# A change to a kernel

A Trainium2 kernel in raw Bass. Each change is traced through the code before it is run; then its result is given, and at the end why.

## The inputs

From the reference program:

~~~python
kernel_name = 'mk_adaln_d2_jaxref_r8_f8a209'
~~~

The reference program's inputs, by name, type and shape:

~~~text
L0_attn_x: float32 [16, 512, 128]
L0_attn_W_q: float32 [128, 128]
L0_attn_W_k: float32 [128, 128]
L0_attn_W_v: float32 [128, 128]
L0_attn_W_o: float32 [128, 128]
L0_attn_W_down_kv: float32 [128, 32]
L0_attn_W_up_k: float32 [32, 128]
L0_attn_W_up_v: float32 [32, 128]
L0_ffn_router_w: float32 [8, 128]
L0_ffn_router_b: float32 [8]
L0_ffn_lang_w: float32 [4, 128]
L0_ffn_lang_b: float32 [4]
L0_ffn_w1: float32 [8, 128, 512]
L0_ffn_b1: float32 [8, 512]
L0_ffn_w2: float32 [8, 512, 128]
L0_ffn_b2: float32 [8, 128]
L0_c: float32 [16, 128]
L0_wmod: float32 [128, 768]
L1_attn_w_qkv: float32 [128, 384]
L1_attn_w_out: float32 [128, 128]
L1_ffn_router_w: float32 [128, 8]
L1_ffn_router_b: float32 [8]
L1_ffn_w1: float32 [8, 128, 1024]
L1_ffn_b1: float32 [8, 1024]
L1_ffn_w2: float32 [8, 512, 128]
L1_ffn_b2: float32 [8, 128]
L1_c: float32 [16, 128]
L1_wmod: float32 [128, 768]
~~~

## The kernel

This version passes the check below. Parts that the changes do not touch are left out, as marked.

~~~python
from contextlib import ExitStack
import numpy as np
import concourse.bass as bass
from concourse import mybir
F32 = mybir.dt.float32
BF16 = mybir.dt.bfloat16
ALU = mybir.AluOpType
ACT = mybir.ActivationFunctionType
AX = mybir.AxisListType
P = 128
NB, S, D = 16, 512, 128
NH, HD = 16, 8
# ... lines 13 to 26 left out
def constants():
# ... lines 28 to 32 left out
    rows = np.stack([q_behind, q_before, k_behind, k_before]).astype(np.float32)
# ... lines 34 to 36 left out
    ident = np.eye(P, dtype=np.float32)
# ... lines 38 to 42 left out
    head = (np.arange(P)[:, None] // HD % 4 == np.arange(4)[None, :]).astype(np.float32)
# ... lines 44 to 51 left out
    def sem(name):
        taken.append(nc.alloc_semaphore(name=prefix + name))
        return taken[-1]
# ... lines 55 to 59 left out
def modulation(nc, cT, wmod, cols, gates, shifts):
    with ExitStack() as ctx:
        sb = lambda n, s, d=F32: ctx.enter_context(nc.sbuf_tensor(n, s, d))
        sem = semaphores_of(nc, ctx, "mo_")
# ... lines 64 to 74 left out
        loaded, expd, dve, mm_cols, mm_gates, stored = (sem("mod_" + n) for n in
# ... lines 76 to 134 left out
def decayed_attention(nc, x, xo, cols, gates, w_q, w_k, w_v, w_o, w_down, w_up_k, w_up_v, k_rows, k_late, k_ident):
    with ExitStack() as ctx:
        sb = lambda n, s, d=F32: ctx.enter_context(nc.sbuf_tensor(n, s, d))
        ps = lambda n, s: ctx.enter_context(nc.psum_tensor(n, s, F32))
        sem = semaphores_of(nc, ctx, "da_")
        ident = sb("ident", [P, P])
        identb = sb("identb", [P, P], BF16)
        late = sb("late", [P, 2 * S - P])
        rows = sb("rows", [P, 4, S])
# ... lines 144 to 183 left out
        pmisc = ps("pmisc", [P, S])
        const_in = sem("const_in")
        turned = sem("turned")
        cleared = sem("cleared")
# ... lines 188 to 205 left out
        misc_full = sem("misc_full")
        misc_free = sem("misc_free")
# ... lines 208 to 217 left out
        recip = sem("recip")
        otok_ready = sem("otok_ready")
        oT_ready = sem("oT_ready")
        gated = sem("gated")
        xout_ready = sem("xout_ready")
# ... lines 223 to 258 left out
        with nc.Block() as block:
# ... lines 260 to 265 left out
                def hold(s, v):
                    sp.wait_ge(s, v)
                    sp.sem_inc(tick["sp"], 1)
# ... lines 269 to 318 left out
                def hold(s, v):
                    pe.wait_ge(s, v)
                    pe.sem_inc(tick["pe"], 1)
# ... lines 322 to 496 left out
            def _(act):
                def hold(s, v):
                    act.wait_ge(s, v)
                    act.sem_inc(tick["act"], 1)
                def normalise(p, par):
# ... lines 502 to 504 left out
                    for c in range(NC):
                        last = nc.scalar.activation(xn[:, c, :], xin[par][:, c, :], ACT.Identity,
                                                    bias=nmr[:, c:c + 1], scale=rstd[:, c:c + 1])
                    last.then_inc(xn_ready, 1)
                def modulate(p, par, n):
                    hold(misc_full, n + 1)
                    nc.scalar.activation(hT[:], pmisc[:], ACT.Identity, bias=mcol[par][:, 0:1],
                                         scale=mcol[par][:, 1:2]).then_inc(misc_free, 1)
# ... lines 513 to 553 left out
                nc.scalar.activation(wq_turned[:].rearrange("p (d h) -> p d h", d=HD),
                                     wq[:].rearrange("p (h d) -> p d h", d=HD), ACT.Copy).then_inc(turned, 1)
                nc.scalar.activation(wup_turned[:].rearrange("p (d h) -> p d h", d=HD),
                                     wup[:, 0, :].rearrange("p (h d) -> p d h", d=HD), ACT.Copy).then_inc(turned, 1)
                def after(s_from, value, s_to):
                    hold(s_from, value)
                    act.sem_inc(s_to, 1)
# ... lines 561 to 571 left out
                def values(b, par, n):
                    hold(misc_full, n + 1)
                    nc.scalar.activation(vx[par][:, :, :, 0:HD], pmisc[:].rearrange("p (c h d) -> p c h d", c=NC, h=NH),
                                         ACT.Copy).then_inc(misc_free, 1)
# ... lines 576 to 632 left out
            def _(dve):
                def hold(s, v):
                    dve.wait_ge(s, v)
                    dve.sem_inc(tick["dve"], 1)
                for par in range(2):
                    nc.vector.memset(vx[par][:, :, :, HD:HD + 1], 1.0).then_inc(cleared, 1)
                    nc.vector.memset(vx[par][:, :, :, HD + 1:], 0.0)
                    nc.vector.memset(stack_kb[par][0:KMAX, :, :], 0.0)
                    nc.vector.memset(stack_kb[par][KMAX:P, :, :], 1.0).then_inc(cleared, 1)
                    nc.vector.memset(stack_ka[par][0:KMAX, :, :], 0.0)
                    nc.vector.memset(stack_ka[par][KMAX:P, :, :], 1.0).then_inc(cleared, 1)
                nc.vector.memset(half[:], -0.5)
                nc.vector.memset(pot[:], 0.0).then_inc(cleared, 1)
                dve.wait_ge(const_in, 160)
                def statistics(p, par, nth):
# ... lines 648 to 658 left out
                    nc.vector.tensor_scalar(mv[:, :, 1], mv[:, :, 1], LN_EPS, None, ALU.add).then_inc(stats, 1)
                def shift(p):
                    hold(rstd_ready, p + 1)
                    nc.vector.scalar_tensor_tensor(out=nmr[:], in0=mv[:, :, 0], scalar=-1.0, in1=rstd[:],
                                                   op0=ALU.mult, op1=ALU.mult).then_inc(nmr_ready, 1)
                def decay(p, which, n):
# ... lines 665 to 670 left out
                    nc.vector.tensor_tensor(full[:, 1, :], pmisc[:], rows[:, 2 * which + 1, :], ALU.mult)\
                        .then_inc(misc_free, 1)
# ... lines 673 to 684 left out
                def split_maxima(unit, u):
# ... lines 686 to 688 left out
                    nc.vector.tensor_scalar(cpart[:, par, :, 0, :], c, -1.0, None, ALU.mult).then_inc(csplit, 1)
                    hold(csplit, 4 * unit + 1)
                    nc.vector.scalar_tensor_tensor(out=crest[:], in0=c, scalar=-1.0, in1=cpart[:, par, :, 0, :],
                                                   op0=ALU.mult, op1=ALU.subtract).then_inc(csplit, 1)
# ... lines 693 to 697 left out
                def normalise_heads(unit, u, n):
# ... lines 699 to 702 left out
                    nc.vector.reciprocal(rsum[:], t[:, :, :, HD]).then_inc(recip, 1)
                    hold(recip, unit + 1)
                    nc.vector.tensor_tensor(otok[:, :, 32 * u:32 * u + 32].rearrange("p c (j d) -> p c j d", j=4),
                                            t[:, :, :, 0:HD],
                                            rsum[:].unsqueeze(3).to_broadcast([P, NC, 4, HD]),
                                            ALU.mult).then_inc(misc_free, 1)
                    hold(misc_free, n + 1)
                    dve.sem_inc(otok_ready, 1)
# ... lines 711 to 713 left out
                def add_residual(b, par, nth, n):
                    hold(misc_full, n + 1)
                    hold(res_in[par], 32 * (nth + 1))
                    nc.vector.tensor_tensor(xout, pmisc[:].rearrange("p (c d) -> p c d", c=NC),
                                            gate[par][:].unsqueeze(1).to_broadcast([P, NC, D]), ALU.mult)\
                        .then_inc(misc_free, 1)
                    hold(misc_free, n + 1)
                    nc.vector.tensor_tensor(xout, xout, xres[par][:], ALU.add).then_inc(xout_ready, 1)
# ... lines 722 to 771 left out
            def _(pool):
                def hold(s, v):
                    pool.wait_ge(s, v)
                    pool.sem_inc(tick["pool"], 1)
# ... lines 776 to 797 left out
                pool.wait_ge(cleared, 7)
# ... lines 799 to 823 left out
                                remainder(b + 2, 1)
                            if f == 15:
                                low(b + 2, 1)
# ... lines 827 to 832 stand in the diff
    def __init__(self, eng, sem, tick):
        self.eng, self.sem, self.tick, self.base, self.count = eng, sem, tick, 0, 0
    def start(self, base):
# ... lines 836 to 841 left out
def pairs(eng, body, n):
    body(0)
    with eng.Fori(1, n) as i:
        body(eng.snap(i))
def later(i):
    return not isinstance(i, int) or i > 0
def route(nc, name, x, shifts, w_router, biases, k_ident, k_prefix, k_iota, k_base, k_row, xs, pos_out, weight_out, cnt_out,
          top):
    nl = w_router.shape[1]
    with ExitStack() as ctx:
        sb = lambda n, s, d=F32: ctx.enter_context(nc.sbuf_tensor(f"{name}_{n}", s, d))
        ps = lambda n, s: ctx.enter_context(nc.psum_tensor(f"{name}_{n}", s, F32))
        sem = semaphores_of(nc, ctx, name + "_")
        U32 = mybir.dt.uint32
        ident = sb("ident", [P, P])
        before = sb("before", [P, P])
        ones = sb("ones", [P, P])
        wr = sb("wr", [P, nl])
        bias = sb("bias", [P, nl])
# ... lines 861 to 881 left out
        both = sb("both", [P, NC, NE])
# ... lines 883 to 893 left out
        const_in, cleared, x_in, x_used, h_ready, hT_full, hT_ready, log_full, exp_in, exp_out, hot_ready, pre_full, \
            pos_ready, stats, rstd_ready, chain_s, tail_ready, cnt_saved = (
                sem(n) for n in ("const_in", "cleared", "x_in", "x_used", "h_ready", "hT_full", "hT_ready",
# ... lines 897 to 904 left out
        with nc.Block() as block:
            @block.sync
            def _(sp):
                def hold(s, v):
                    sp.wait_ge(s, v)
                    sp.sem_inc(tick["sp"], 1)
# ... lines 911 to 916 left out
                for bvec in biases:
                    n = bvec.shape[0]
                    sp.dma_start(bias[:, o:o + n], bvec.unsqueeze(0).to_broadcast([P, n])).then_inc(const_in, 16)
                    o += n
                sp.wait_ge(cleared, 1)
# ... lines 922 to 924 left out
                with sp.Fori(0, NB) as b:
# ... lines 926 to 928 left out
                    sp.dma_start(shift[:], shifts[b].unsqueeze(0).to_broadcast([P, 2, D])).then_inc(x_in, 16)
# ... lines 930 to 932 left out
                sp.wait_ge(zeroed, 16 * (NE * TILE // P))
            @block.tensor
            def _(pe):
                def hold(s, v):
                    pe.wait_ge(s, v)
                    pe.sem_inc(tick["pe"], 1)
                pe.wait_ge(const_in, 16 * (6 + len(biases)))
                pe.wait_ge(cleared, 1)
# ... lines 941 to 964 left out
            def _(act):
                def hold(s, v):
                    act.wait_ge(s, v)
                    act.sem_inc(tick["act"], 1)
                with act.Fori(0, NB) as b:
                    b = act.snap(b)
                    hold(hT_full, b + 1)
                    nc.scalar.activation(hT[:], ph[:], ACT.Copy).then_inc(hT_ready, 1)
# ... lines 973 to 978 left out
            def _(dve):
                def hold(s, v):
                    dve.wait_ge(s, v)
                    dve.sem_inc(tick["dve"], 1)
# ... lines 983 to 986 left out
                nc.vector.memset(half[:], -0.5).then_inc(cleared, 1)
# ... lines 988 to 1000 left out
                def batch(b, i, par):
# ... lines 1002 to 1009 left out
                    nc.vector.tensor_scalar(mv[:, :, 1], mv[:, :, 1], LN_EPS, None, ALU.add).then_inc(stats, 1)
# ... lines 1011 to 1072 left out
                def pair(i):
                    for par in range(2):
                        batch(2 * i + par, i, par)
                        assert chain.count == CHAIN, (chain.count, CHAIN)
# ... lines 1077 to 1084 left out
            def _(pool):
                def hold(s, v):
                    pool.wait_ge(s, v)
                    pool.sem_inc(tick["pool"], 1)
                pool.wait_ge(cleared, 1)
# ... lines 1090 to 1113 left out
                pool.wait_ge(zeroed2, 16 * NE * (TILE // P))
# ... lines 1115 to 1121 left out
def experts(nc, name, xs, ys, cnt, w1, b1T, w2, b2, k_ident, k_tiles, glu, top):
    NT = top * NB * S // TILE + NE
    NJ = HID // P
    with ExitStack() as ctx:
        sb = lambda n, s, d=F32: ctx.enter_context(nc.sbuf_tensor(f"{name}_{n}", s, d))
        ps = lambda n, s: ctx.enter_context(nc.psum_tensor(f"{name}_{n}", s, F32))
        sem = semaphores_of(nc, ctx, name + "_")
        I32 = mybir.dt.int32
        ident = sb("ident", [P, P])
        ids = sb("ids", [1, NT])
        cn = sb("cn", [1, NE])
        cni = sb("cni", [1, NE], I32)
        cnt_t = sb("cnt_t", [1, NE])
        cum = sb("cum", [1, NE])
        hit = sb("hit", [1, 2, NE, NT])
        who = sb("who", [1, NT])
# ... lines 1138 to 1148 stand in the diff
        ysb = [sb(f"ysb{i}", [P, 2, D]) for i in range(2)]
        pT = ps("pT", [P, 2, TILE])
        phid = [ps(f"phid{j}", [P, 2, TILE]) for j in range(NJ)]
        py = [ps(f"py{i}", [P, 512]) for i in range(2)]
# ... lines 1153 to 1159 stand in the diff
        with nc.Block() as block:
            @block.sync
            def _(sp):
                def hold(s, v):
                    sp.wait_ge(s, v)
                    sp.sem_inc(tick["sp"], 1)
                sp.dma_start(ident[:], k_ident).then_inc(const_in, 16)
# ... lines 1167 to 1177 stand in the diff
                        sp.dma_start(xt[par][:], xs[bass.ds(row, TILE), :].rearrange("(c p) d -> p c d", p=P))\
                            .then_inc(loaded[par], 16)
                        sp.dma_start(w1s[par][:], w1[ex]).then_inc(loaded[par], 16)
                        sp.dma_start(b1s[par][:], b1T[ex]).then_inc(loaded[par], 16)
                        sp.dma_start(w2s[par][:], w2[ex].rearrange("(j p) d -> p j d", p=P)).then_inc(loaded[par], 16)
                        sp.dma_start(b2s[par][:], b2[ex].unsqueeze(0).to_broadcast([P, D])).then_inc(loaded[par], 16)
            @block.tensor
            def _(pe):
                def hold(s, v):
                    pe.wait_ge(s, v)
# ... lines 1188 to 1246 stand in the diff
                    dve.wait_ge(s, v)
                    dve.sem_inc(tick["dve"], 1)
                chain = Chain(dve, chain_s, tick["dve"])
                chain.start(0)
                dve.wait_ge(const_in, 48)
                tiles_before(nc, chain, cn, cni, cnt_t, cum)
                for e in range(NE):
                    nc.vector.tensor_scalar(hit[:, 0, e, :], ids[:], cum[:, e:e + 1], None, ALU.is_ge)
                    last = nc.vector.tensor_scalar(hit[:, 1, e, :], ids[:], cum[:, e:e + 1], cnt_t[:, e:e + 1], ALU.is_ge,
                                                   ALU.mult)
                chain(last)
                nc.vector.tensor_reduce(who[:], hit[:, 0].rearrange("p e t -> p t e"), AX.X, ALU.add)
                chain(nc.vector.tensor_reduce(first[:], hit[:, 1].rearrange("p e t -> p t e"), AX.X, ALU.add))
                chain(nc.vector.tensor_tensor(rowf[:], ids[:], first[:], ALU.subtract))
                chain(nc.vector.tensor_scalar(rowf[:], rowf[:], float(TILE), None, ALU.mult))
                chain(nc.vector.scalar_tensor_tensor(out=rowf[:], in0=who[:], scalar=float(REGION), in1=rowf[:],
# ... lines 1263 to 1291 stand in the diff
                    pool.wait_ge(s, v)
                    pool.sem_inc(tick["pool"], 1)
                pool.wait_ge(planned, 1)
                with pool.Fori(0, NT // 2) as i:
# ... lines 1296 to 1302 stand in the diff
                    pool.wait_ge(stored[par], 16 * (NT // 2))
def combine(nc, name, x, xo, ys, pos_in, weight_in, cnt, gates, k_iota, k_base, top):
    with ExitStack() as ctx:
        sb = lambda n, s, d=F32: ctx.enter_context(nc.sbuf_tensor(f"{name}_{n}", s, d))
        sem = semaphores_of(nc, ctx, name + "_")
# ... lines 1308 to 1319 left out
        add = sb("add", [P, NC, top])
# ... lines 1321 to 1325 left out
        loaded, pos_in_s, gathered, stored = ([sem(f"{n}{i}") for i in range(2)]
# ... lines 1327 to 1329 left out
        LOADS = 16 * (2 + (top == 2))
        with nc.Block() as block:
            @block.sync
            def _(sp):
                def hold(s, v):
                    sp.wait_ge(s, v)
                    sp.sem_inc(tick["sp"], 1)
                sp.dma_start(iota[:], k_iota.unsqueeze(0).to_broadcast([P, NC, NE])).then_inc(const_in, 16)
                sp.dma_start(base[:], k_base.unsqueeze(0).to_broadcast([P, NE])).then_inc(const_in, 16)
                sp.dma_start(cn[:], cnt[0].unsqueeze(0).to_broadcast([P, NE])).then_inc(const_in, 16)
                sp.sem_inc(done, 2)
                with sp.Fori(0, NB // 2) as i:
                    i = sp.snap(i)
                    for par in range(2):
# ... lines 1344 to 1346 left out
                        sp.dma_start(xin[par][:], x[b].rearrange("(c p) d -> p c d", p=P)).then_inc(loaded[par], 16)
                        sp.dma_start(gate[par][:], gates[b].unsqueeze(0).to_broadcast([P, D])).then_inc(loaded[par], 16)
                        if top == 2:
                            sp.dma_start(wts[par][:], weight_in[b]).then_inc(loaded[par], 16)
            @block.gpsimd
            def _(pool):
                def hold(s, v):
                    pool.wait_ge(s, v)
                    pool.sem_inc(tick["pool"], 1)
# ... lines 1356 to 1366 left out
            def _(dve):
                def hold(s, v):
                    dve.wait_ge(s, v)
                    dve.sem_inc(tick["dve"], 1)
                chain = Chain(dve, chain_s, tick["dve"])
                for par in range(2):
                    dve.sem_inc(stored[par], 16)
# ... lines 1374 to 1381 left out
                with dve.Fori(0, NB // 2) as i:
                    i = dve.snap(i)
                    for par in range(2):
# ... lines 1385 to 1417 left out
                        nc.vector.tensor_tensor(out[par][:], out[par][:], xin[par][:], ALU.add).then_inc(done, 1)
            @block.scalar
            def _(act):
                def hold(s, v):
                    act.wait_ge(s, v)
                    act.sem_inc(tick["act"], 1)
                with act.Fori(0, NB // 2) as i:
                    i = act.snap(i)
                    for par in range(2):
                        hold(done, 2 * i + par + 3)
                        act.dma_start(xo[2 * i + par].rearrange("(c p) d -> p c d", p=P), out[par][:])\
                            .then_inc(stored[par], 16)
                for par in range(2):
                    act.wait_ge(stored[par], 16 * (NB // 2 + 1))
WIN = 32
# ... lines 1433 to 1436 left out
def window_attention(nc, x, xo, cols, gates, w_qkv, w_out, k_ident, k_head, k_band):
    with ExitStack() as ctx:
        sb = lambda n, s, d=F32: ctx.enter_context(nc.sbuf_tensor("wa_" + n, s, d))
        ps = lambda n, s: ctx.enter_context(nc.psum_tensor("wa_" + n, s, F32))
        sem = semaphores_of(nc, ctx, "wa_")
        ident = sb("ident", [P, P])
        head = sb("head", [P, 4])
        band = sb("band", [P, 2, BPU, 2 * WIN])
# ... lines 1445 to 1451 left out
        stat = sb("stat", [P, NC, 6])
        mv = sb("mv", [P, NC, 2])
        rstd = sb("rstd", [P, NC])
# ... lines 1455 to 1460 stand in the diff
        s = [sb(f"s{i}", [P, BPU, 2 * WIN]) for i in range(4)]
        mx = [sb(f"mx{i}", [P, BPU]) for i in range(4)]
        sm = sb("sm", [P, 2, 4, BPU])
        pT = [sb(f"pT{i}", [P, 4, P]) for i in range(2)]
# ... lines 1465 to 1467 left out
        psc = [ps(f"psc{i}", [P, BPU, 2 * WIN]) for i in range(4)]
        ptr = ps("ptr", [P, 4, P])
        pov = ps("pov", [P, 4, 4, 2, 4 * HD])
# ... lines 1471 to 1480 stand in the diff
        tick = {e: sem("tick_" + e) for e in ("pe", "dve", "act", "pool", "sp")}
        ORDER = ["T2p", "WOp", "h", "q", "k", "v0", "v1"]
        PRO = ["h", "q", "k", "v0", "v1"]
        class Body:
            def __init__(self, b, half, par, at, prev=True, nxt=True):
                self.b, self.half, self.par, self.at, self.prev, self.nxt = b, half, par, at, prev, nxt
                self.uses = [n for n in ORDER if (prev or n not in ("T2p", "WOp")) and (nxt or n in ("T2p", "WOp"))]
# ... lines 1488 to 1501 left out
        with nc.Block() as block:
            @block.sync
            def _(sp):
                def hold(s_, v):
                    sp.wait_ge(s_, v)
                    sp.sem_inc(tick["sp"], 1)
# ... lines 1508 to 1510 left out
                def load(p, par):
                    if not isinstance(p, int) or p >= 2:
                        hold(ht_ready, p - 1)
                    sp.dma_start(xin[par][:], x[p].rearrange("(c p) d -> p c d", p=P)).then_inc(loaded[par], 16)
                    sp.dma_start(mcol[par][:], cols[p]).then_inc(loaded[par], 16)
                def load_residual(p, par):
# ... lines 1517 to 1519 left out
                    sp.dma_start(gate[par][:], gates[p].unsqueeze(0).to_broadcast([P, D])).then_inc(kept[par], 16)
                def store(b, par):
                    hold(xout_ready, b + 1)
                    sp.dma_start(xo[b].rearrange("(c p) d -> p c d", p=P), xout[par][:]).then_inc(stored[par], 16)
# ... lines 1524 to 1536 left out
                for par in range(2):
                    sp.wait_ge(stored[par], 16 * (NB // 2))
            @block.tensor
            def _(pe):
                def hold(s_, v):
                    pe.wait_ge(s_, v)
                    pe.sem_inc(tick["pe"], 1)
# ... lines 1544 to 1546 left out
                def four(src, n):
# ... lines 1548 to 1550 left out
                    last.then_inc(misc_full, 1)
# ... lines 1552 to 1554 left out
                def project(p, which, n):
# ... lines 1556 to 1558 left out
                    nc.tensor.matmul(pmisc[:], wqkv[:, which * D:(which + 1) * D], hT[:, WIN:], start=True, stop=True)\
                        .then_inc(misc_full, 1)
                def values(q, n):
                    misc(n)
                    for m in range(4):
                        for w in range(2):
                            o = WIN * (2 * (4 * q + m) + w)
                            last = nc.tensor.matmul(pmisc[64 * w:64 * w + 64, m * D:(m + 1) * D], hT[:, o:o + 2 * WIN],
                                                    wqkv[:, 2 * D:3 * D], start=True, stop=True, skip_group_check=True)
                    last.then_inc(misc_full, 1)
                def scores(b, par, u):
                    n = UNITS * b + u
# ... lines 1571 to 1576 stand in the diff
                        blk = BPU * h2 + i
                        last = nc.tensor.matmul(psc[g][:, i, :], qm[par][:, blk, 4 * g:4 * g + 4].rearrange("p j q -> p (j q)"),
                                                kT[par][:, WIN * blk:WIN * blk + 2 * WIN], start=True, stop=True,
                                                skip_group_check=True)
                    last.then_inc(scored, 1)
                def turn_p(b, u):
                    n = UNITS * b + u
                    hold(exped, n + 1)
                    if not isinstance(n, int) or n >= 1:
                        hold(pT_ready, n)
                    for m in range(4):
                        last = nc.tensor.transpose(ptr[:, m, :], s[u % 4][:, 2 * m:2 * m + 2, :]
                                                   .rearrange("p b k -> p (b k)"), ident[:])
                    last.then_inc(turned, 1)
                def weigh(b, par, u):
# ... lines 1592 to 1600 left out
                    last.then_inc(weighed, 1)
                def project_out(b, n):
# ... lines 1603 to 1607 left out
                    last.then_inc(misc_full, 1)
                pe.wait_ge(const_in, 80)
                pe.wait_ge(cleared, 2)
# ... lines 1611 to 1651 left out
            def _(act):
                def hold(s_, v):
                    act.wait_ge(s_, v)
                    act.sem_inc(tick["act"], 1)
                def after(s_from, value, s_to):
                    hold(s_from, value)
                    act.sem_inc(s_to, 1)
                def normalise(p, par):
                    hold(nmr_ready, p + 1)
                    if not isinstance(p, int) or p >= 1:
                        hold(ht_ready, p)
                    for c in range(NC):
                        last = nc.scalar.activation(xn[:, c, :], xin[par][:, c, :], ACT.Identity,
                                                    bias=nmr[:, c:c + 1], scale=rstd[:, c:c + 1])
                    last.then_inc(xn_ready, 1)
                def modulate(p, par, n):
                    hold(misc_full, n + 1)
                    nc.scalar.activation(hT[:, WIN:], pmisc[:], ACT.Identity, bias=mcol[par][:, 0:1],
                                         scale=mcol[par][:, 1:2]).then_inc(misc_free, 1)
                    after(misc_free, n + 1, ht_ready)
# ... lines 1672 to 1688 stand in the diff
                        hold(misc_full, at + q + 1)
                        for w in range(2):
                            rows = slice(64 * w, 64 * w + 64)
                            last = nc.scalar.activation(vw[par][rows, 4 * q:4 * q + 4, w, :],
                                                        pmisc[rows].rearrange("p (m d) -> p m d", m=4), ACT.Copy)
                        last.then_inc(misc_free, 1)
                    after(misc_free, at + 2, kv_ready)
# ... lines 1696 to 1698 left out
                def keep_turned(b, u):
# ... lines 1700 to 1703 left out
                    nc.scalar.activation(pT[u % 2][:], ptr[:], ACT.Copy).then_inc(pT_ready, 1)
                act.wait_ge(const_in, 80)
                act.wait_ge(cleared, 2)
# ... lines 1707 to 1731 left out
                keep(oT[:], pmisc[:], at)
                after(misc_free, at + 1, oT_ready)
            @block.vector
            def _(dve):
                def hold(s_, v):
                    dve.wait_ge(s_, v)
                    dve.sem_inc(tick["dve"], 1)
                nc.vector.memset(half[:], -0.5)
                nc.vector.memset(hT[:, 0:WIN], 0.0)
                for par in range(2):
                    nc.vector.memset(kT[par][:, 0:WIN], 0.0)
# ... lines 1743 to 1748 stand in the diff
                        hold(xn_ready, p)
                    for c in range(NC):
                        last = nc.vector.bn_stats(stat[:, c, :], xin[par][:, c, :])
                    last.then_inc(stats, 1)
# ... lines 1753 to 1755 left out
                    last.then_inc(stats, 1)
                    hold(stats, 3 * p + 2)
                    nc.vector.tensor_scalar(mv[:, :, 1], mv[:, :, 1], LN_EPS, None, ALU.add).then_inc(stats, 1)
                def shift(p):
# ... lines 1760 to 1765 stand in the diff
                    if not isinstance(n, int) or n >= 4:
                        hold(turned, n - 3)
                        hold(summed, n - 3)
                    nc.vector.scalar_tensor_tensor(out=s[u % 4][:], in0=psc[u % 4][:], scalar=1.0 / float(np.sqrt(HD)),
                                                   in1=band[:, u // 4], op0=ALU.mult, op1=ALU.add).then_inc(masked, 1)
                    hold(masked, n + 1)
                    nc.vector.tensor_reduce(mx[u % 4][:], s[u % 4][:], AX.X, ALU.max)\
                        .then_inc(gated, 1)
                def total(b, u):
                    n = UNITS * b + u
                    hold(exped, n + 1)
                    if u % 4 == 0 and (not isinstance(b, int) or b >= 1):
                        hold(unpacked, 2 * b + u // 4 - 1)
                    nc.vector.tensor_reduce(sm[:, u // 4, u % 4, :], s[u % 4][:], AX.X, ALU.add).then_inc(summed, 1)
                def unpack(b, h2):
                    n = 2 * b + h2
                    hold(summed, 4 * n + 4)
                    nc.vector.reciprocal(sm[:, h2], sm[:, h2]).then_inc(recip, 1)
# ... lines 1784 to 1797 left out
                    last.then_inc(unpacked, 1)
                    if h2 == 1:
                        hold(unpacked, n + 1)
                        dve.sem_inc(otok_ready, 1)
                def residual(b, par, nth, n):
                    hold(misc_full, n + 1)
                    hold(kept[par], 32 * nth + 32)
                    if not isinstance(nth, int) or nth >= 1:
                        hold(stored[par], 16 * nth)
                    nc.vector.tensor_tensor(xout[par][:], pmisc[:].rearrange("p (c d) -> p c d", c=NC),
                                            gate[par][:].unsqueeze(1).to_broadcast([P, NC, D]), ALU.mult)\
                        .then_inc(misc_free, 1)
                    hold(misc_free, n + 1)
# ... lines 1811 to 1822 stand in the diff
                            mask(b + 1, v - UNITS)
                        total(b, u)
                        if u == 0 and k.prev:
# ... lines 1826 to 1830 left out
                        if u == 0 and k.nxt:
# ... lines 1832 to 1837 left out
            def _(pool):
                def hold(s_, v):
                    pool.wait_ge(s_, v)
                    pool.sem_inc(tick["pool"], 1)
# ... lines 1842 to 1849 left out
                nc.gpsimd.memset(qm[1][:], 0.0).then_inc(cleared, 1)
                pool.wait_ge(cleared, 2)
# ... lines 1852 to 1917 left out
~~~

## The check

Each version is built for the chip and then run in the instruction-level simulator with its race detector on. The run must end, and the outputs must be finite and agree with the reference within bounds. A version can fail by a data race, a semaphore race, a deadlock, NaN or inf, wrong values, a read of memory that it has not written, or a refusal by the build. The simulator fills memory that was never written with NaN and refuses most reads of bytes that still belong to an earlier tile.

## Change 1, to the kernel above

~~~diff
--- before.py
+++ after.py
@@ -827,6 +827,7 @@
                 batches(pool, body)
 TILE = 256
 NE = 8
+DEEP = 4
 HID = 512
 REGION = NB * S + TILE
 class Chain:
@@ -1138,11 +1139,11 @@
         first = sb("first", [1, NT])
         rowf = sb("rowf", [1, NT])
         plan = sb("plan", [1, 2, NT], I32)
-        xt = [sb(f"xt{i}", [P, 2, D]) for i in range(2)]
-        w1s = [sb(f"w1s{i}", [P, HID * (2 if glu else 1)]) for i in range(2)]
-        w2s = [sb(f"w2s{i}", [P, NJ, D]) for i in range(2)]
-        b1s = [sb(f"b1s{i}", [P, NJ * (2 if glu else 1)]) for i in range(2)]
-        b2s = [sb(f"b2s{i}", [P, D]) for i in range(2)]
+        xt = [sb(f"xt{i}", [P, 2, D]) for i in range(DEEP)]
+        w1s = [sb(f"w1s{i}", [P, HID * (2 if glu else 1)]) for i in range(DEEP)]
+        w2s = [sb(f"w2s{i}", [P, NJ, D]) for i in range(DEEP)]
+        b1s = [sb(f"b1s{i}", [P, NJ * (2 if glu else 1)]) for i in range(DEEP)]
+        b2s = [sb(f"b2s{i}", [P, D]) for i in range(DEEP)]
         xT = [sb(f"xT{i}", [P, TILE]) for i in range(2)]
         act_out = [sb(f"act_out{i}", [P, NJ, TILE]) for i in range(2)]
         sig = [sb(f"sig{i}", [P, NJ, TILE]) for i in range(2)] if glu else None
@@ -1153,7 +1154,7 @@
         const_in, planned, chain_s, turned, xT_ready, hidden, sig_ready, act_ready, y_full, y_ready = (
             sem(n) for n in ("const_in", "planned", "chain", "turned", "xT_ready", "hidden", "sig_ready",
                              "act_ready", "y_full", "y_ready"))
-        loaded = [sem(f"loaded{i}") for i in range(2)]
+        loaded = [sem(f"loaded{i}") for i in range(DEEP)]
         stored = [sem(f"stored{i}") for i in range(2)]
         tick = {e: sem("tick_" + e) for e in ("pe", "dve", "act", "pool", "sp")}
         LOADS = 16 * 5
@@ -1167,11 +1168,11 @@
                 sp.dma_start(ids[:], k_tiles[0:NT].unsqueeze(0)).then_inc(const_in, 16)
                 sp.dma_start(cn[:], cnt).then_inc(const_in, 16)
                 sp.wait_ge(planned, 1)
-                sp.sem_inc(y_ready, 2)
-                with sp.Fori(0, NT // 2) as i:
+                sp.sem_inc(y_ready, DEEP)
+                with sp.Fori(0, NT // DEEP) as i:
                     i = sp.snap(i)
-                    for par in range(2):
-                        t = 2 * i + par
+                    for par in range(DEEP):
+                        t = DEEP * i + par
                         row = sp.value_load(plan[0:1, 0, bass.ds(t, 1)], min_val=0, max_val=(NE + 1) * REGION - TILE)
                         ex = sp.value_load(plan[0:1, 1, bass.ds(t, 1)], min_val=0, max_val=NE - 1)
                         hold(y_ready, t + 1)
@@ -1188,59 +1189,64 @@
                     pe.sem_inc(tick["pe"], 1)
                 pe.wait_ge(const_in, 48)
                 pe.sem_inc(act_ready, NJ * 2)
-                def turn(i, t, par):
-                    hold(loaded[par], LOADS * (i + 1))
-                    if par == 0:
-                        for c in range(2):
-                            last = nc.tensor.transpose(pT[:, par, c * P:(c + 1) * P], xt[par][:, c, :], ident[:])
-                    else:
-                        hold(xT_ready, t)
-                        for c in range(2):
-                            last = nc.tensor.transpose(pT[:, par, c * P:(c + 1) * P], xt[par][:, c, :], ident[:])
+                def turn(i, t, q):
+                    hold(loaded[q % DEEP], LOADS * (i + q // DEEP + 1))
+                    for c in range(2):
+                        last = nc.tensor.transpose(pT[:, q % 2, c * P:(c + 1) * P], xt[q % DEEP][:, c, :], ident[:])
                     last.then_inc(turned, 1)
-                def up(t, par):
+                def up(t, q):
                     hold(xT_ready, t + 1)
+                    w = w1s[q % DEEP]
                     for j in range(NJ):
                         hold(act_ready, NJ * (t + 1) + j + 1)
-                        last = nc.tensor.matmul(phid[j][:, 0, :], w1s[par][:, j * P:(j + 1) * P], xT[par][:],
+                        last = nc.tensor.matmul(phid[j][:, 0, :], w[:, j * P:(j + 1) * P], xT[q % 2][:],
                                                 start=True, stop=True, skip_group_check=True)
                         if glu:
                             o = HID + j * P
-                            last = nc.tensor.matmul(phid[j][:, 1, :], w1s[par][:, o:o + P], xT[par][:],
+                            last = nc.tensor.matmul(phid[j][:, 1, :], w[:, o:o + P], xT[q % 2][:],
                                                     start=True, stop=True, skip_group_check=True)
                         last.then_inc(hidden, 1)
-                def down(t, par):
+                def down(t, q):
+                    hold(y_ready, DEEP + t - 1)
                     for j in range(NJ):
                         hold(act_ready, NJ * (t + 2) + j + 1)
                         for c in range(2):
-                            last = nc.tensor.matmul(py[par][:, c * D:(c + 1) * D], act_out[par][:, j, c * P:(c + 1) * P],
-                                                    w2s[par][:, j, :], start=(j == 0 and c == 0), stop=(j == NJ - 1),
+                            last = nc.tensor.matmul(py[q % 2][:, c * D:(c + 1) * D],
+                                                    act_out[q % 2][:, j, c * P:(c + 1) * P],
+                                                    w2s[q % DEEP][:, j, :], start=(j == 0 and c == 0), stop=(j == NJ - 1),
                                                     skip_group_check=True)
                     last.then_inc(y_full, 1)
-                with pe.Fori(0, NT // 2) as i:
-                    i = pe.snap(i)
-                    for par in range(2):
-                        turn(i, 2 * i + par, par)
-                        up(2 * i + par, par)
-                    for par in range(2):
-                        down(2 * i + par, par)
+                def steps(i, end=False):
+                    for q in range(DEEP):
+                        t = DEEP * i + q
+                        if not end or q + 2 < DEEP:
+                            turn(i, t + 2, q + 2)
+                        if not end or q + 1 < DEEP:
+                            up(t + 1, q + 1)
+                        down(t, q)
+                turn(0, 0, 0)
+                up(0, 0)
+                turn(0, 1, 1)
+                with pe.Fori(0, NT // DEEP - 1) as i:
+                    steps(pe.snap(i))
+                steps(NT // DEEP - 1, True)
             @block.scalar
             def _(act):
                 def hold(s, v):
                     act.wait_ge(s, v)
                     act.sem_inc(tick["act"], 1)
-                with act.Fori(0, NT // 2) as i:
+                with act.Fori(0, NT // DEEP) as i:
                     i = act.snap(i)
-                    for par in range(2):
-                        t = 2 * i + par
+                    for q in range(DEEP):
+                        t, par = DEEP * i + q, q % 2
                         for j in range(NJ):
                             hold(hidden, NJ * t + j + 1)
                             if glu:
                                 nc.scalar.activation(sig[par][:, j, :], phid[j][:, 1, :], ACT.Sigmoid,
-                                                     bias=b1s[par][:, NJ + j:NJ + j + 1]).then_inc(sig_ready, 1)
+                                                     bias=b1s[q][:, NJ + j:NJ + j + 1]).then_inc(sig_ready, 1)
                             else:
                                 nc.scalar.activation(act_out[par][:, j, :], phid[j][:, 0, :], ACT.Gelu,
-                                                     bias=b1s[par][:, j:j + 1]).then_inc(act_ready, 1)
+                                                     bias=b1s[q][:, j:j + 1]).then_inc(act_ready, 1)
             @block.vector
             def _(dve):
                 def hold(s, v):
@@ -1263,29 +1269,37 @@
                                                      op0=ALU.mult, op1=ALU.add))
                 nc.vector.tensor_copy(plan[:, 0, :], rowf[:])
                 nc.vector.tensor_scalar(plan[:, 1, :], who[:], float(NE - 1), None, ALU.min).then_inc(planned, 1)
-                def turn(t, par):
+                def turn(t, q):
                     hold(turned, t + 1)
-                    nc.vector.tensor_copy(xT[par][:], pT[:, par, :]).then_inc(xT_ready, 1)
-                def down(i, t, par):
+                    nc.vector.tensor_copy(xT[q % 2][:], pT[:, q % 2, :]).then_inc(xT_ready, 1)
+                def up(t, q):
+                    for j in range(NJ if glu else 0):
+                        hold(sig_ready, NJ * t + j + 1)
+                        nc.vector.scalar_tensor_tensor(out=act_out[q % 2][:, j, :], in0=phid[j][:, 0, :],
+                                                       scalar=b1s[q % DEEP][:, j:j + 1], in1=sig[q % 2][:, j, :],
+                                                       op0=ALU.add, op1=ALU.mult).then_inc(act_ready, 1)
+                def down(i, t, q):
                     hold(y_full, t + 1)
-                    if later(i):
-                        hold(stored[par], 16 * i)
-                    nc.vector.tensor_tensor(ysb[par][:], py[par][:, 0:2 * D].rearrange("p (c d) -> p c d", c=2),
-                                            b2s[par][:].unsqueeze(1).to_broadcast([P, 2, D]), ALU.add)\
+                    if later(i) or q >= 2:
+                        hold(stored[q % 2], 16 * (DEEP // 2 * i + q // 2))
+                    nc.vector.tensor_tensor(ysb[q % 2][:], py[q % 2][:, 0:2 * D].rearrange("p (c d) -> p c d", c=2),
+                                            b2s[q][:].unsqueeze(1).to_broadcast([P, 2, D]), ALU.add)\
                         .then_inc(y_ready, 1)
-                def pair(i):
-                    for par in range(2):
-                        t = 2 * i + par
-                        turn(t, par)
-                        if glu:
-                            for j in range(NJ):
-                                hold(sig_ready, NJ * t + j + 1)
-                                nc.vector.scalar_tensor_tensor(out=act_out[par][:, j, :], in0=phid[j][:, 0, :],
-                                                               scalar=b1s[par][:, j:j + 1], in1=sig[par][:, j, :],
-                                                               op0=ALU.add, op1=ALU.mult).then_inc(act_ready, 1)
-                    for par in range(2):
-                        down(i, 2 * i + par, par)
-                pairs(dve, pair, NT // 2)
+                def steps(i, end=False):
+                    for q in range(DEEP):
+                        t = DEEP * i + q
+                        if not end or q + 2 < DEEP:
+                            turn(t + 2, q + 2)
+                        if not end or q + 1 < DEEP:
+                            up(t + 1, q + 1)
+                        down(i, t, q)
+                turn(0, 0)
+                up(0, 0)
+                turn(1, 1)
+                steps(0)
+                with dve.Fori(1, NT // DEEP - 1) as i:
+                    steps(dve.snap(i))
+                steps(NT // DEEP - 1, True)
             @block.gpsimd
             def _(pool):
                 def hold(s, v):
@@ -1296,7 +1310,7 @@
                     i = pool.snap(i)
                     for par in range(2):
                         t = 2 * i + par
-                        hold(y_ready, t + 3)
+                        hold(y_ready, DEEP + t + 1)
                         pool.dma_start(ys[bass.ds(t * TILE, TILE), :].rearrange("(c p) d -> p c d", p=P), ysb[par][:])\
                             .then_inc(stored[par], 16)
                 for par in range(2):
@@ -1455,6 +1469,7 @@
         nmr = sb("nmr", [P, NC])
         xn = sb("xn", [P, NC, D])
         hT = sb("hT", [P, WIN + S])
+        qT = sb("qT", [P, S])
         qm = [sb(f"qm{i}", [P, NBLK, D // HD, WIN]) for i in range(2)]
         kT = [sb(f"kT{i}", [P, WIN + S]) for i in range(2)]
         vw = [sb(f"vw{i}", [P, NBLK // 2, 2, D]) for i in range(2)]
@@ -1471,10 +1486,10 @@
         pmisc = ps("pmisc", [P, S])
         names = ("const_in", "cleared", "stats", "rstd_ready", "nmr_ready", "xn_ready", "misc_full", "misc_free",
                  "ht_ready", "kv_ready", "scored", "masked", "lowered", "exped", "summed", "turned", "pT_ready",
-                 "weighed", "unpacked", "otok_ready", "oT_ready", "xout_ready", "recip", "gated", "q_ready")
+                 "weighed", "unpacked", "otok_ready", "oT_ready", "xout_ready", "recip", "gated", "q_ready", "qT_ready")
         (const_in, cleared, stats, rstd_ready, nmr_ready, xn_ready, misc_full, misc_free, ht_ready, kv_ready, scored,
          masked, lowered, exped, summed, turned, pT_ready, weighed, unpacked, otok_ready, oT_ready, xout_ready, recip,
-         gated, q_ready) = (sem(n) for n in names)
+         gated, q_ready, qT_ready) = (sem(n) for n in names)
         loaded = [sem(f"loaded{i}") for i in range(2)]
         kept = [sem(f"kept{i}") for i in range(2)]
         stored = [sem(f"stored{i}") for i in range(2)]
@@ -1571,6 +1586,8 @@
                     g, h2 = u % 4, u // 4
                     if u == 0:
                         hold(kv_ready, b + 1)
+                    if u < 4:
+                        hold(q_ready, 4 * b + u + 1)
                     if not isinstance(n, int) or n >= 4:
                         hold(masked, n - 3)
                     for i in range(BPU):
@@ -1672,17 +1689,12 @@
                 def keep(dst, src, n):
                     hold(misc_full, n + 1)
                     nc.scalar.activation(dst, src, ACT.Copy).then_inc(misc_free, 1)
-                def mask_q(n, par):
-                    hold(misc_full, n + 1)
-                    for g in range(4):
-                        rows = slice(32 * g, 32 * g + 32)
-                        for j in range(4):
-                            last = nc.scalar.activation(qm[par][rows, :, 4 * g + j, :],
-                                                        pmisc[rows].rearrange("p (b q) -> p b q", q=WIN),
-                                                        ACT.Copy, scale=head[rows, j:j + 1])
-                    last.then_inc(misc_free, 1)
                 def rest(p, par, at):
-                    mask_q(at + 1, par)
+                    if not isinstance(p, int) or p >= 1:
+                        hold(q_ready, 4 * p)
+                    hold(misc_full, at + 2)
+                    nc.scalar.activation(qT[:], pmisc[:], ACT.Copy).then_inc(misc_free, 1)
+                    after(misc_free, at + 2, qT_ready)
                     keep(kT[par][:, WIN:], pmisc[:], at + 2)
                 def vals(p, par, at):
                     for q in range(2):
@@ -1743,6 +1755,7 @@
                     nc.vector.memset(vw[par][:], 0.0)
                 nc.vector.memset(qm[0][:], 0.0).then_inc(cleared, 1)
                 dve.wait_ge(const_in, 80)
+                dve.wait_ge(cleared, 2)
                 def statistics(p, par, nth):
                     hold(loaded[par], 32 * nth + 32)
                     if not isinstance(p, int) or p >= 1:
@@ -1760,6 +1773,14 @@
                     hold(rstd_ready, p + 1)
                     nc.vector.scalar_tensor_tensor(out=nmr[:], in0=mv[:, :, 0], scalar=-1.0, in1=rstd[:],
                                                    op0=ALU.mult, op1=ALU.mult).then_inc(nmr_ready, 1)
+                def by_head(p, par, g):
+                    hold(qT_ready, p + 1)
+                    rows = slice(32 * g, 32 * g + 32)
+                    for j in range(4):
+                        last = nc.vector.tensor_scalar(qm[par][rows, :, 4 * g + j, :],
+                                                       qT[rows].rearrange("p (b q) -> p b q", q=WIN),
+                                                       head[rows, j:j + 1], None, ALU.mult)
+                    last.then_inc(q_ready, 1)
                 def mask(b, u):
                     n = UNITS * b + u
                     hold(scored, n + 1)
@@ -1811,12 +1832,16 @@
                     nc.vector.tensor_tensor(xout[par][:], xout[par][:], xres[par][:], ALU.add).then_inc(xout_ready, 1)
                 statistics(0, 0, 0)
                 shift(0)
+                for g in range(4):
+                    by_head(0, 0, g)
                 for u in range(AHEAD):
                     mask(0, u)
                 def body(k):
                     b, par = k.b, k.par
                     for u in range(UNITS):
                         v = u + AHEAD
+                        if k.nxt and u >= 4:
+                            by_head(b + 1, 1 - par, u - 4)
                         if v < UNITS:
                             mask(b, v)
                         elif k.nxt:
~~~

### Trace

1. Hunks in order.
- `DEEP = 4`.
- experts: `xt`, `w1s`, `w2s`, `b1s`, `b2s` and `loaded` grow from 2 to 4.
- SP: credit `y_ready` 4, loop `NT // DEEP`.
- PE: pipelined `turn(t+2)`, `up(t+1)`, `down(t)`; touches PSUM `pT`, `phid`, `py`; the wait `hold(xT_ready, t)` inside `turn` is removed.
- ACT: loop of 4, `b1s[q]`.
- DVE: the same pipelining; new `stored` count.
- Pool: wait `DEEP + t + 1`.
- window attention: new `qT`, new semaphore `qT_ready`; `scores` waits on `q_ready`; `mask_q` is replaced by an ACT copy into `qT`; DVE gains `wait_ge(cleared, 2)` and `by_head`.

2. Trip counts. NB·S/TILE = 8192/256 = 32, so NT = 40 (top 1) or 72 (top 2). Both divide by 4, giving 10 or 18 trips. Pool still runs NT//2 trips over all tiles.

3. `loaded` counts. `turn(i, t+2, q+2)` waits `LOADS * (i + (q+2)//4 + 1)` on slot (q+2)%4. With i=0, q=0: tile 2, slot 2, 80. With q=2: tile 4, slot 0, 160. With i=8, q=3: tile 37, slot 1, 800, the tenth load. In the end step q+2<4 gives tiles 38 and 39 at 800. The counts match. The load of tile t+4 waits on `y_ready`, which follows the use of tile t, so one group is in flight per semaphore.

4. `y_ready`. Its value is 4 plus the finished DVE downs. SP load t waits t+1, meaning down(t-4) is done; that covers `b2s`, `w2s`, and, through `y_full` and `act_ready`, `w1s`, `b1s`, `xt`. PE `down` waits `DEEP + t - 1`, meaning DVE down(t-2) has read `py[q % 2]`; at t=0 the value 3 is met by SP's credit. Pool waits 4+t+1, down(t) done. `stored`: i=0, q=2 waits 16 for tile 0's store; i=1, q=0 waits 32 for tiles 0 and 2. The last Pool wait `16 * (NT // 2)` is unchanged. These close.

5. Deadlock in experts? PE order: turn0, up0, turn1, turn2, up1, down0, turn3, up2, down1. DVE order is identical. PE turn(t+2) needs load t+2, which needs DVE down(t-2), issued two steps earlier. up(t) waits `act_ready` 4(t+1)+j+1 against a credit of 8: t=0 is free, t=1 needs activation (0, j). With glu, DVE up0 precedes. No cycle forms.

6. The bank of `pT`. `ps("pT", [P, 2, TILE])` holds 512 fp32 per partition, 2 KiB, the size of one bank; `pT[:, 0, :]` and `pT[:, 1, :]` are its two 1 KiB halves on all 128 partitions. The Trainium skill, page "PSUM — Partial Sum Buffer", states that a TensorE write and a VectorE read on the same bank and quadrant collide even at disjoint columns, so the guard is by bank, not by address. In the old code, par 1 had `hold(xT_ready, t)`, and par 0 followed `up(t-1)` with `hold(xT_ready, t)`. Every transpose therefore came after the copy of the preceding tile. Does the new order keep that?

7. Prologue by hand. PE turn0 writes half 0, `turned`=1. up0 holds `xT_ready` 1, the copy of tile 0 done. turn1 writes half 1, `turned`=2; ordered after copy 0. The loop then begins with turn2, whose only wait is `loaded[2]` ≥ 80. It writes half 0. The same-address hazard is against copy 0, which is covered. DVE `turn(1, 1)` holds `turned` 2 and reads half 1, `tensor_copy(xT[1], pT[:, 1, :])`. PE has not waited for `xT_ready` 2; that wait is first made in up1, after turn2. Nothing orders the TensorE write of half 0 for tile 2 with the VectorE read of half 1 for tile 1, and both lie in one bank. With tile 2 already loaded, the two become ready at the same moment, after turn1 completes. This is an unordered PSUM bank conflict on every build. Without glu, DVE up0 is empty and the copy starts at once.

8. Middle trips. Step t issues turn(t+2) after up(t) of the step before, which held `xT_ready` t+1, copy t. Copy t+1 is not covered directly. It is covered indirectly or not: step t-1's down holds `y_ready` for DVE down(t-3), and DVE runs turn(t+1) in step t-1, after down(t-2). That is later, so it gives no cover. With glu, PE down(t-1) holds `act_ready` for DVE up(t-1), which DVE issues before turn(t+1). No cover either. The conflict recurs for every tile up to NT-1.

9. Other experts buffers. `xT[q % 2]` overwritten by DVE turn(t+2): `turned` t+3 fires on a transpose after up(t) on PE; matmuls complete in program order per the Trainium skill, "TensorE: Matmul & The Clock Gate". `act_out` for t+2 is written after `hidden` of up(t+2), which follows down(t) on PE. `sig[par]` for t+2 follows up(t+2), which waited `act_ready` of tile t+1. The `py` group keeps `start` on its first matmul only, with both groups whole inside one `down`. SBUF growth per slot is about 7.5 KiB, small. Four more slot loads use `value_load` four times per trip; register limits are not stated.

10. Window attention, `qT`. ACT writes it after `q_ready` ≥ 4p, all `by_head` reads of batch p-1, and `misc_full` at+2, the same count as the removed `mask_q(at + 1)`. `after(misc_free, at + 2, qT_ready)` waits for the copy's completion. DVE reads after `qT_ready` p+1. `scores` holds `q_ready` 4b+u+1 for group g=u; units 4 to 7 reuse groups already waited on. `q_ready` existed as a name before; its other uses, if any, lie in lines left out. The operand and pointer scalar of `by_head` start in the same quadrant, in SBUF, legal for VectorE.

11. `qm` ordering. `wait_ge(cleared, 2)` orders both memsets before the first `by_head`. Overwriting `qm[1 - par]` for batch b+1 follows DVE `mask(b-1, 7)`, which held `scored` for the last reader. Whether `by_head(b + 1, …)` at u≥4 can close a cycle with ACT's `rest` depends on the ACT and PE bodies, which are left out.

12. Weighing. The semaphore counts close and no printed cycle appears. The missing order between the transposes into `pT` and the copy from the other half of the same bank is present in the printed lines from tile 2 on and depends on no unseen code. The possible deadlock in window attention is unproven. The forecast is a data race, a PSUM bank conflict on `pT` in the first experts call.

Verdict before the run: it fails with a data race (chance of passing: 14 in 100).

### Result

The version failed with a data race.

~~~text
PsumBankConflict: PSUM bank conflict (core 0): PE WRITE(e0_pT) and the earlier DVE READ(e0_pT) both use PSUM bank 0, partitions 0-31, and nothing orders them: the earlier instruction is DVE instruction #3613 and engine PE is only synchronized with DVE instructions through #3612.
Prior Instruction I-14833 : DVE TensorCopy out=[dt.float32@e0_xT1_set:[[256, 128], [1, 256]]] in=[dt.float32@e0_pT_set+256:[[512, 128], [1, 256]]]  update:S[e0_xT_ready]++1
Current Instruction I-14332 :  PE Matmult out=[dt.float32@e0_pT_set:[[512, 128], [1, 128]]] in=[dt.float32@e0_ident_set:[[128, 128], [1, 128]], dt.float32@e0_xt2_set:[[256, 128], [1, 128]]] start_tensor_calc=True stop_tensor_calc=True is_transpose=True tile_size=(128, 128) tile_position=(0, 0) 
~~~

## Trying a fix

Step 7 found it. DVE #3613 copies `e0_pT` from offset 256, tile 1's half, into `e0_xT1`; the PE transpose of `e0_xt2` writes half 0 while synchronized only through #3612. Restoring the removed `hold(xT_ready, t)` in PE `turn` also covers step 8's later tiles.

~~~diff
--- before.py
+++ after.py
@@ -1192,4 +1192,6 @@
                 def turn(i, t, q):
                     hold(loaded[q % DEEP], LOADS * (i + q // DEEP + 1))
+                    if q > 0:
+                        hold(xT_ready, t)
                     for c in range(2):
                         last = nc.tensor.transpose(pT[:, q % 2, c * P:(c + 1) * P], xt[q % DEEP][:, c, :], ident[:])
~~~

Count t on `xT_ready` covers every copy through tile t-1 before the transpose of tile t. DVE issues that copy one step earlier, before its `up` and `down` of that step, so no cycle forms in experts. Only the first `turn` has q equal to 0. The remaining risk is a hidden fault in window attention, where the order of `rest` and `by_head` rests partly on left-out bodies. A pass is more likely than not. Chance of passing: 83 in 100.

The patched version passed the check.

The pass confirms the one wait in the simulator; it was not run on a chip. The patch cures the fault. It gives up overlapping tile t's transposes with the copy of tile t-1. With seven banks in use, separating the halves of `pT` also fits. "DVE issues that copy one step earlier, before its `up` and `down`" is false for early tiles: `turn(1, 1)` stands in the prologue, after `up(0, 0)`.

## Why change 1 failed

The rule that decides the case is in the Trainium skill, "PSUM — Partial Sum Buffer": a TensorE write and a VectorE read of one bank × quadrant must be ordered even at disjoint columns. Before the change, par 1 was protected by `hold(xT_ready, t)` in `turn`, par 0 by the preceding `up`. By that page a chip is harmed too when the accesses overlap: `PSUM_COLLISION`, status 1004, and mostly wrong data for the reader.

The trace in hindsight. Step 7 decided it, using step 6's bank size. One count in step 9 is false: SP calls `value_load` twice per tile, for `row` and `ex`, so eight times per trip of four tiles, not four, and the change adds two slots, not four. This does not bear on the fault. Step 2's 40 and 72 took NB = 16, S = 512, NE = 8; step 3's 80, 160 and 800 recount. Step 8's recurrence on later tiles was not run, but follows from the code. Step 9 left register limits open, and steps 10 and 11 rested on left-out lines for `q_ready` and a cycle with `rest`. The patched version adds only the wait in PE `turn`, so in the simulator these doubts close with its pass; the trace named no second fault.

To carry over. When a change lets TensorE run further ahead over a double-buffered PSUM tensor, compute whether both halves lie in one 2 KiB bank on the same quadrants; if so, each write must be ordered, by its own wait or by an earlier one, against the other engine's read of the other half, not only of its own addresses. List which removed or moved waits gave that order before.
